# A change to a kernel

A Trainium2 kernel in raw Bass. Each change is traced through the code before it is run; then its result is given, and at the end why.

## The inputs

From the reference program:

~~~python
kernel_name = 'mk_xattn_ffn_d2_seqx_r8_6f5bc6'
~~~

The reference program's inputs, by name, type and shape:

~~~text
x: float32 [4, 256, 256]
ctx_2048: float32 [4, 512, 256]
mask_BxS2_ik0: int32 [4, 512]
L0_xattn_Wq: float32 [256, 256]
L0_xattn_bq: float32 [256]
L0_xattn_Wk: float32 [256, 256]
L0_xattn_bk: float32 [256]
L0_xattn_Wv: float32 [256, 256]
L0_xattn_bv: float32 [256]
L0_xattn_Wo: float32 [256, 256]
L0_xattn_bo: float32 [256]
L0_xattn_ln_gamma: float32 [256]
L0_xattn_ln_beta: float32 [256]
L0_xattn_residual_scale: float32 []
L0_ffn_w_router: float32 [8, 256]
L0_ffn_wg: float32 [8, 640, 256]
L0_ffn_wu: float32 [8, 640, 256]
L0_ffn_wd: float32 [8, 256, 640]
L0_ffn_sg: float32 [2, 640, 256]
L0_ffn_su: float32 [2, 640, 256]
L0_ffn_sd: float32 [2, 256, 640]
L1_xattn_Wq: float32 [256, 256]
L1_xattn_bq: float32 [256]
L1_xattn_Wkv: float32 [256, 512]
L1_xattn_bkv: float32 [512]
L1_xattn_Wp: float32 [256, 256]
L1_xattn_bp: float32 [256]
L1_ffn_Wr: float32 [256, 8]
L1_ffn_Wg: float32 [8, 256, 176]
L1_ffn_Wu: float32 [8, 256, 176]
L1_ffn_Wd: float32 [8, 176, 256]
L1_ffn_Sg: float32 [256, 704]
L1_ffn_Su: float32 [256, 704]
L1_ffn_Sd: float32 [704, 256]
L1_ffn_Wsg: float32 [256, 1]
~~~

## The kernel

This version passes the check below. Parts that the changes do not touch are left out, as marked.

~~~python
from contextlib import ExitStack
import concourse.bass as bass
from concourse import mybir
F32 = mybir.dt.float32
F32R = mybir.dt.float32r
BF16 = mybir.dt.bfloat16
I32 = mybir.dt.int32
ALU = mybir.AluOpType
ACT = mybir.ActivationFunctionType
AX = mybir.AxisListType
P = 128
BATCH, SEQ, KEYS, D = 4, 256, 512, 256
H, HD = 16, 16
NT = BATCH * SEQ // P
NK = BATCH * KEYS // P
KT = KEYS // P
QT = SEQ // P
# ... lines 18 to 20 left out
MAGIC = 1.5 * 2.0 ** 23
LN255 = 5.541263545158426
NE = 8
# ... lines 24 to 50 left out
def setup_block(nc, sh, dram, sem):
    with ExitStack() as ctx:
# ... lines 53 to 58 left out
        with nc.Block() as block:
# ... lines 60 to 66 left out
            def _(act):
# ... lines 68 to 74 left out
                for name, flat, wide in (("k0", sh.w_hi, sh.wk_hi), ("k0", sh.w_lo, sh.wk_lo),
                                         ("q0", sh.w_hi, sh.wq_hi), ("q0", sh.w_lo, sh.wq_lo)):
                    for c in range(C):
                        at = WEIGHTS[name][0] + c * D
                        src = flat[0][:, at:at + D].bitcast(F32)
                        if name == "k0":
                            act.activation(wide[:, c, :, :].rearrange("p k (s d) -> p k s d", d=ROW),
                                           src.rearrange("p (k d) -> p k d", d=ROW).unsqueeze(2).to_broadcast(
                                               [P, H // 2, P // ROW, ROW]), ACT.Copy).then_inc(expanded, 1)
                        else:
                            for i in range(2):
                                act.activation(
                                    wide[:, c, i:H:2, :].rearrange("p k (s i d) -> p k s i d", i=2, d=HD)[:, :, :, i, :],
                                    src.rearrange("p (k i d) -> p k i d", i=2, d=HD)[:, :, i, :].unsqueeze(
                                        2).to_broadcast([P, H // 2, P // ROW, HD]), ACT.Copy).then_inc(expanded, 1)
                act.wait_ge(expanded, 6 * C)
            @block.gpsimd
            def _(pool):
# ... lines 93 to 96 left out
                pool.affine_select(out=sh.ident[:, :], in_=sh.ident[:, :], compare_op=ALU.not_equal, fill=1.0,
                                   base=0, pattern=[[-1, P]], channel_multiplier=1).then_inc(pool_set, 1)
                pool.wait_ge(pool_set, 2)
                pool.tensor_copy(sh.ident_bf[:, :], sh.ident[:, :]).then_inc(pool_set, 1)
# ... lines 101 to 104 left out
            def _(dve):
                step = Chain(dve, dve_set)
                for layer, lo, hi, arrived in ((0, 0, CUT, w0_in), (1, CUT, WCOLS, w1_in)):
# ... lines 108 to 111 left out
                    if layer == 0:
                        dve.sem_inc(w0_split, 1)
# ... lines 114 to 116 left out
                step(dve.tensor_scalar(sh.score_max[:, :, 0], mask_f[:, :], 8 * CLIP, -4 * CLIP, ALU.mult, ALU.add))
# ... lines 118 to 131 left out
def transpose_split_act(act, sh, banks, done, hi_ready):
    for n in range(2 * C):
        half, c = n // C, n % C
        act.wait_ge(done, n + 1)
        act.activation(sh.xt_hi[:, c, half * 512:(half + 1) * 512], banks[n][:, :], ACT.Copy).then_inc(hi_ready, 1)
# ... lines 137 to 144 left out
    last = None
# ... lines 146 to 151 left out
def weight(sh, name, c, lo=0, hi=None):
    at, cols = WEIGHTS[name]
    layer, at = (1, at - CUT) if at >= CUT else (0, at)
# ... lines 155 to 157 left out
def norm_dve(dve, step, source, stats, aggr, rstd, std_asked, std_ready):
    for t in range(NT):
        last = dve.bn_stats(stats[:, t, :], source[:, t, :])
# ... lines 161 to 166 left out
        last = dve.bn_aggr(aggr[:, t, :], stats[:, t, :])
# ... lines 168 to 172 left out
    dve.tensor_scalar(rstd[:, :], aggr[:, :, 1], EPS, None, ALU.add).then_inc(std_asked, 1)
# ... lines 174 to 178 left out
def norm_block(nc, sh, sem, tag, router=None):
    with ExitStack() as ctx:
        def sb(name, shape, dt=F32):
            return ctx.enter_context(nc.sbuf_tensor(f"{name}_{tag}", shape, dt))
# ... lines 183 to 187 left out
        turned, hi_ready, lo_ready = sem(f"turned_{tag}"), sem(f"hi_ready_{tag}"), sem(f"lo_ready_{tag}")
        dve_step, logits_ready = sem(f"dve_step_{tag}"), sem(f"logits_ready_{tag}")
        asked, answered = sem(f"exp_asked_{tag}"), sem(f"exp_ready_{tag}")
        if router:
            wide = NE + 2 if router == "r1" else NE
            scores, work = sb("scores", [P, NT, NE]), sb("work", [P, NT, NE])
# ... lines 194 to 196 left out
        with nc.Block() as block:
            @block.tensor
            def _(pe):
                transpose_split_pe(pe, sh, xn, banks, xn_ready, turned)
# ... lines 201 to 210 left out
            def _(act):
                norm_act(act, rstd, std_asked, std_ready)
                transpose_split_act(act, sh, banks, turned, hi_ready)
                if router:
                    act.wait_ge(asked, 1)
                    act.activation(scores[:, :, :], scores[:, :, :], ACT.Exp,
                                   scale=-1.0 if router == "r0" else 1.0).then_inc(answered, 1)
                    if router == "r1":
                        act.activation(gate[:, :], gate[:, :], ACT.Exp, scale=-1.0).then_inc(answered, 1)
            @block.vector
            def _(dve):
# ... lines 222 to 233 left out
                if router == "r0":
                    dve.tensor_scalar(scores[:, :, :], logits[:, :, :], -87.0, None, ALU.max).then_inc(asked, 1)
                    dve.wait_ge(answered, 1)
                    step(dve.tensor_scalar(scores[:, :, :], scores[:, :, :], 1.0, None, ALU.add))
                    step(dve.reciprocal(scores[:, :, :], scores[:, :, :]))
                else:
                    step(dve.tensor_reduce(best[:, :], logits[:, :, 0:NE], AX.X, ALU.max))
                    step(dve.tensor_scalar(gate[:, :], logits[:, :, NE], -87.0, None, ALU.max))
                    dve.tensor_tensor(scores[:, :, :], logits[:, :, 0:NE], over(best),
                                      ALU.subtract).then_inc(asked, 1)
                    dve.wait_ge(answered, 2)
                    step(dve.tensor_reduce(best[:, :], scores[:, :, :], AX.X, ALU.add))
                    step(dve.reciprocal(best[:, :], best[:, :]))
                    step(dve.tensor_tensor(scores[:, :, :], scores[:, :, :], over(best), ALU.mult))
                    step(dve.tensor_scalar(gate[:, :], gate[:, :], 1.0, None, ALU.add))
                    step(dve.reciprocal(gate[:, :], gate[:, :]))
                priority = sh.priority[:, :].unsqueeze(1).to_broadcast([P, NT, NE])
                step(dve.tensor_copy(work[:, :, :], scores[:, :, :]))
                for turn in range(2):
# ... lines 253 to 256 left out
                    if turn == 0:
                        step(dve.tensor_tensor(sel[:, :, :], order[:, :, :], over(best), ALU.is_equal))
                        step(dve.scalar_tensor_tensor(out=work[:, :, :], in0=sel[:, :, :], scalar=-4.0,
                                                      in1=work[:, :, :], op0=ALU.mult, op1=ALU.add))
                    else:
                        step(dve.tensor_tensor(order[:, :, :], order[:, :, :], over(best), ALU.is_equal))
                        step(dve.tensor_tensor(sel[:, :, :], sel[:, :, :], order[:, :, :], ALU.add))
                step(dve.tensor_tensor(scores[:, :, :], scores[:, :, :], sel[:, :, :], ALU.mult))
                if router == "r0":
                    step(dve.tensor_reduce(best[:, :], scores[:, :, :], AX.X, ALU.add))
                    step(dve.reciprocal(best[:, :], best[:, :]))
                    step(dve.tensor_tensor(sh.comb[:, :, 1:NE + 1, 0], scores[:, :, :], over(best), ALU.mult))
                    step(dve.memset(sh.comb[:, :, NE + 1:FFN0.experts + 1, 0], 1.0))
                else:
                    step(dve.tensor_copy(sh.comb[:, :, 1:NE + 1, 0], scores[:, :, :]))
# ... lines 272 to 274 left out
def attention0_block(nc, sh, dram, sem):
    W = QT * P
    QUADS = H // 4
    FILLS = 4
    with ExitStack() as ctx:
        def sb(name, shape, dt=F32):
            return ctx.enter_context(nc.sbuf_tensor(name, shape, dt))
# ... lines 282 to 289 left out
        proj = [ctx.enter_context(nc.psum_tensor(f"proj{i}", [P, 512], F32)) for i in range(2)]
        score = [ctx.enter_context(nc.psum_tensor(f"score0_{i}", [P, 4, W], F32)) for i in range(2)]
# ... lines 292 to 294 left out
        score_done, clip_done, exp_done, pv_done = sem("score_done"), sem("clip_done"), sem("exp_done"), sem("pv_done")
        probs_set, init, outs_done, recip_done = sem("probs_set"), sem("init0"), sem("outs_done"), sem("recip_done")
        v_done, v_free, turn_done, turn_free = sem("v_done"), sem("v_free"), sem("turn_done0"), sem("turn_free")
        with nc.Block() as block:
# ... lines 299 to 305 left out
            def _(pool):
                def split(n):
                    pool.tensor_scalar(ctx_hi[:, :, :], ctx_raw[:, :, :], 1.0, 0.0, ALU.mult,
                                       ALU.add).then_inc(ctx_hi_done, 1)
# ... lines 310 to 316 left out
                with pool.Fori(0, BATCH) as b:
                    pool.wait_ge(ctx_in, 16 * b + 32)
                    pool.wait_ge(proj_done, FILLS * (QUADS * b + QUADS))
                    pool.sem_inc(ctx_turn, 1)
                    split(b + 1)
            @block.tensor
            def _(pe):
                def fill(n, quad, tokens):
                    bank = proj[n % 2]
                    if n < 2:
                        for j in range(2):
                            head = 4 * quad + 2 * n + j
                            last = three_pass(
                                pe, bank[:, j * W:(j + 1) * W],
                                lambda c: (sh.wq_hi[:, c, head, :], sh.wq_lo[:, c, head, :]),
                                lambda c: (sh.xt_hi[:, c, tokens], sh.xt_lo[:, c, tokens]), start=True, stop=True)
                    else:
                        pair = 2 * quad + n - 2
                        last = three_pass(
                            pe, bank[:, :], lambda c: (sh.wk_hi[:, c, pair, :], sh.wk_lo[:, c, pair, :]),
                            lambda c: (ctx_hi[:, c, :], ctx_lo[:, c, :]), start=True, stop=True)
                    last.then_inc(proj_done, 1)
# ... lines 339 to 346 left out
                def scores(par, i):
                    for h in range(4):
                        last = pe.matmul(score[i % 2][:, h, :], keys[par][:, h // 2, i * P:(i + 1) * P],
                                         queries[par][:, h, :], start=True, stop=True)
                    last.then_inc(score_done, 1)
                def weigh(group, quad, i):
                    pe.wait_ge(exp_done, 4 * group + i + 3)
                    for h in range(4):
                        last = pe.matmul(out[quad % 2][h * ROW:(h + 1) * ROW, 0:W],
                                         values[quad // 2][:, i, quad % 2 * 4 + h, :],
                                         probs[i][:, h, :], start=i == 0, stop=i == KT - 1, skip_group_check=True)
                    last.then_inc(pv_done, 1)
                def turn_outputs(group):
# ... lines 360 to 362 left out
                    last.then_inc(turn_done, 1)
                pe.sem_inc(turn_done, 1)
                for n in range(FILLS):
# ... lines 366 to 369 left out
                    fill(n, 0, slice(0, W))
# ... lines 371 to 373 left out
                scores(0, 0)
                pe.wait_ge(v_free, 1)
                fill(0, 1, slice(0, W))
                pe.wait_ge(init, 5)
                pe.wait_ge(probs_set, 2)
                with pe.Fori(0, BATCH) as b:
# ... lines 380 to 383 left out
                    for g in range(QUADS):
                        group, par = QUADS * b + g, g % 2
                        for i in range(3):
                            pe.wait_ge(clip_done, 4 * group + i + 2)
                            scores(par, i + 1)
# ... lines 389 to 394 left out
                            fill(i + 1, (g + 1) % QUADS, tokens(1))
                            if i < 2:
                                weigh(group - 1, (g - 1) % QUADS, i + 2)
                            else:
                                weigh(group, g, 0)
# ... lines 400 to 402 left out
                        else:
                            fill(0, (g + 2) % QUADS, tokens(2))
                        weigh(group, g, 1)
                        pe.wait_ge(proj_free, FILLS * (group + 1) + 4)
                        pe.wait_ge(clip_done, 4 * group + 5)
                        scores(1 - par, 0)
                        turn_outputs(group - 1)
                        if g % 2:
                            pe.wait_ge(v_free, 2 * b + g // 2 + 2)
                            fill(0, (g + 2) % QUADS, tokens(2))
                last = BATCH * QUADS - 1
                weigh(last, QUADS - 1, 2)
                weigh(last, QUADS - 1, 3)
# ... lines 416 to 418 left out
            def _(act):
                def high(group, par, n, quad):
                    act.wait_ge(proj_done, FILLS * group + n + 1)
                    if n < 2:
                        for j in range(2):
                            head = 4 * quad + 2 * n + j
                            ins = act.activation(queries[par][:, 2 * n + j, :], proj[n % 2][:, j * W:(j + 1) * W],
                                                 ACT.Identity, bias=sh.bias_q0[:, head:head + 1])
                    else:
                        pair = 2 * quad + n - 2
                        ins = act.activation(keys[par][:, n - 2, :], proj[n % 2][:, :], ACT.Identity,
                                             bias=sh.bias_k0[:, pair:pair + 1])
                    ins.then_inc(proj_hi, 1)
                def copy_outputs(group, par):
                    act.wait_ge(pv_done, 4 * group + 8)
                    act.wait_ge(turn_done, group + 2)
                    act.activation(outs[:, :], out[par][:, 0:W], ACT.Copy).then_inc(outs_done, 1)
# ... lines 436 to 438 left out
                with act.Fori(0, BATCH) as b:
                    for g in range(QUADS):
                        group, par = QUADS * b + g, g % 2
                        for i in range(KT):
# ... lines 443 to 449 left out
                            act.wait_ge(pv_done, 4 * group + i + 1)
                            act.activation(probs[i][:, :, :], clipped[i % 2][:, :, :], ACT.Exp,
                                           scale=HD ** -0.5).then_inc(exp_done, 1)
# ... lines 453 to 457 left out
            def _(dve):
                def low(group, par, n, quad):
                    dve.wait_ge(proj_hi, FILLS * group + n + 1)
                    if n < 2:
                        rows = slice(2 * ROW, 4 * ROW)
                        for j in range(2):
                            head, dst = 4 * quad + 2 * n + j, queries[par][rows, 2 * n + j, :]
                            ins = dve.scalar_tensor_tensor(
                                out=dst, in0=proj[n % 2][rows, j * W:(j + 1) * W],
                                scalar=sh.bias_q0[rows, head:head + 1], in1=dst.bitcast(F32),
                                op0=ALU.add, op1=ALU.subtract)
                    else:
                        pair = 2 * quad + n - 2
                        for slot in (1, 3):
                            rows = slice(slot * ROW, (slot + 1) * ROW)
                            dst = keys[par][rows, n - 2, :]
                            ins = dve.scalar_tensor_tensor(
                                out=dst, in0=proj[n % 2][rows, :], scalar=sh.bias_k0[rows, pair:pair + 1],
                                in1=dst.bitcast(F32), op0=ALU.add, op1=ALU.subtract)
                    ins.then_inc(proj_free, 1)
                def take_values(half, count):
                    dve.wait_ge(v_done, count)
                    at = ROWS["bv0"] + half * P
                    bias = sh.rows[:, at:at + P].rearrange("p (h d) -> p h d", h=H // 2)
                    dve.tensor_tensor(
                        values[half][:, :, :, 0:HD],
                        proj[0][:, :].rearrange("p (k h d) -> p k h d", k=KT, h=H // 2),
                        bias.unsqueeze(1).to_broadcast([P, KT, H // 2, HD]), ALU.add).then_inc(v_free, 1)
                def finish(group, batch, quad):
                    dve.wait_ge(turn_done, group + 3)
                    turned = proj[1][:, 0:QT * P].rearrange("p (t h d) -> p t h d", t=QT, h=4)
                    dve.reciprocal(recip[:, :, :], turned[:, :, :, HD]).then_inc(recip_done, 1)
                    dve.wait_ge(recip_done, group + 2)
                    dve.tensor_tensor(
                        sh.heads[:, bass.ds(batch * QT, QT), quad * 4 * HD:(quad + 1) * 4 * HD].rearrange(
                            "p t (h d) -> p t h d", h=4),
                        turned[:, :, :, 0:HD], recip[:, :, :].unsqueeze(3).to_broadcast([P, QT, 4, HD]),
                        ALU.mult).then_inc(turn_free, 1)
                for i in range(2):
                    dve.memset(values[i][:, :, :, :], 0.0).then_inc(init, 1)
                dve.memset(out[1][:, 0:W], 0.0).then_inc(init, 1)
                dve.wait_ge(init, 3)
                for i in range(2):
                    dve.memset(values[i][:, :, :, HD:HD + 1], 1.0).then_inc(init, 1)
                dve.wait_ge(init, 5)
                dve.sem_inc(clip_done, 2)
                dve.sem_inc(exp_done, 2)
                dve.sem_inc(pv_done, 2)
                dve.sem_inc(turn_free, 1)
# ... lines 507 to 509 left out
                with dve.Fori(0, BATCH) as b:
                    for g in range(QUADS):
                        group, par = QUADS * b + g, g % 2
                        for i in range(KT):
                            dve.wait_ge(score_done, 4 * group + i + 1)
                            dve.wait_ge(exp_done, 4 * group + i + 1)
                            dve.tensor_scalar(clipped[i % 2][:, :, :], score[i % 2][:, :, :],
# ... lines 517 to 532 left out
def project_block(nc, sh, sem, tag, name):
    with ExitStack() as ctx:
        def sb(n, shape, dt=F32):
            return ctx.enter_context(nc.sbuf_tensor(f"{n}_{tag}", shape, dt))
# ... lines 537 to 540 left out
        ready, turned, hi_ready, lo_ready = (sem(f"{n}_{tag}") for n in ("ready", "turned", "hi_ready", "lo_ready"))
        out_done, dve_step = sem(f"out_done_{tag}"), sem(f"dve_step_{tag}")
        std_asked, std_ready = sem(f"std_asked_{tag}"), sem(f"std_ready_{tag}")
        with nc.Block() as block:
            @block.tensor
            def _(pe):
                transpose_split_pe(pe, sh, sh.heads, banks, ready, turned)
# ... lines 548 to 558 left out
            def _(act):
                transpose_split_act(act, sh, banks, turned, hi_ready)
# ... lines 561 to 563 left out
            def _(dve):
                dve.sem_inc(ready, 8)
# ... lines 566 to 569 left out
                for t in range(NT):
                    dve.wait_ge(out_done, t // 2 + 1)
                    got = outs[t // 2][:, (t % 2) * D:(t % 2 + 1) * D]
                    if name == "o0":
                        step(dve.scalar_tensor_tensor(out=delta[:, t, :], in0=got, scalar=sh.rs[:, 0:1],
                                                      in1=sh.rs_bo[:, :], op0=ALU.mult, op1=ALU.add))
                    else:
                        step(dve.tensor_tensor(delta[:, t, :], got, row("bp1"), ALU.add))
                        step(dve.tensor_tensor(sh.x[:, t, :], sh.x[:, t, :], delta[:, t, :], ALU.add))
                if name == "o0":
                    norm_dve(dve, step, delta, stats, aggr, rstd, std_asked, std_ready)
                    for t in range(NT):
# ... lines 582 to 584 left out
                        step(dve.tensor_tensor(delta[:, t, :], delta[:, t, :], row("beta"), ALU.add))
                        step(dve.tensor_tensor(sh.x[:, t, :], sh.x[:, t, :], delta[:, t, :], ALU.add))
def ffn_block(nc, sh, dram, sem, ffn):
    w, S, E, tag = ffn.width, ffn.steps, ffn.experts, ffn.name
# ... lines 589 to 591 left out
    with ExitStack() as ctx:
        def sb(n, shape, dt=F32):
            return ctx.enter_context(nc.sbuf_tensor(f"{n}_{tag}", shape, dt))
# ... lines 595 to 614 left out
        with nc.Block() as block:
# ... lines 616 to 623 left out
            def _(pool):
# ... lines 625 to 628 left out
                pool.sem_inc(split_done, S)
                with pool.Fori(0, E) as e:
                    for k in range(S):
                        pool.wait_ge(raw_in[k], 32 * e + 32)
                        pool.wait_ge(down_done, e * U + 2 * k + 3)
                        pool.sem_inc(pool_turn, 1)
                        for part, (raw, hi, lo) in enumerate((
# ... lines 636 to 638 left out
                            pool.tensor_scalar(hi, raw, 1.0, 0.0, ALU.mult, ALU.add).then_inc(pool_step, 1)
# ... lines 640 to 644 left out
            def _(pe):
# ... lines 646 to 660 left out
                pe.sem_inc(down_done, U)
# ... lines 662 to 692 left out
            def _(dve):
                def add(e, half):
                    dve.wait_ge(down_done, U + e * U + half)
                    for t in range(half * TH, (half + 1) * TH):
                        dve.scalar_tensor_tensor(
                            out=sh.x[:, t, :], in0=y[t // 2][:, (t % 2) * D:(t % 2 + 1) * D],
                            scalar=sh.comb[:, t, e, :], in1=sh.x[:, t, :], op0=ALU.mult, op1=ALU.add).then_inc(added, 1)
                dve.sem_inc(hid_ready, 1)
                dve.wait_ge(y_zeroed, 1)
                with dve.Fori(0, E) as e:
                    for u in range(U):
# ... lines 704 to 712 left out
                        if u in (0, 1):
                            add(e, u)
                dve.wait_ge(down_done, U + E * U + 1)
                for t in range(NT):
                    dve.scalar_tensor_tensor(
                        out=sh.x[:, t, :], in0=y[t // 2][:, (t % 2) * D:(t % 2 + 1) * D],
                        scalar=sh.comb[:, t, E, :], in1=sh.x[:, t, :], op0=ALU.mult, op1=ALU.add).then_inc(added, 1)
                dve.wait_ge(added, NT * (E + 1))
def keys1_block(nc, sh, dram, sem):
    with ExitStack() as ctx:
        def sb(n, shape, dt=F32):
            return ctx.enter_context(nc.sbuf_tensor(f"{n}_k1", shape, dt))
        KH = KT * H
        ctx_raw = sb("ctx_raw", [P, C, KEYS])
        ctx_hi, ctx_lo = sb("ctx_hi", [P, C, KEYS], F32R), sb("ctx_lo", [P, C, KEYS], F32R)
        keys, scaled, parts = sb("keys", [P, KH, HD]), sb("scaled", [P, KH, HD]), sb("parts", [P, KH, HD])
        scale, inverse = sb("scale", [P, KH]), sb("inverse", [P, KH])
        stage = sb("stage", [P, KH, 4, HD], BF16)
# ... lines 731 to 734 left out
        turn = [ctx.enter_context(nc.psum_tensor(f"turn{i}_k1", [P, 8 * P], BF16)) for i in range(2)]
# ... lines 736 to 738 left out
        stage_done, turned, stacked = sem("stage_done_k1"), sem("turned_k1"), sem("stacked_k1")
# ... lines 740 to 742 left out
        with nc.Block() as block:
# ... lines 744 to 749 left out
            def _(pool):
                pool.sem_inc(ctx_split, 1)
                with pool.Fori(0, BATCH + 1) as b:
                    pool.wait_ge(ctx_in, 16 * b + 16)
                    pool.wait_ge(kv_done, KT * b + 1)
                    pool.sem_inc(pool_turn, 1)
                    pool.tensor_scalar(ctx_hi[:, :, :], ctx_raw[:, :, :], 1.0, 0.0, ALU.mult,
                                       ALU.add).then_inc(ctx_hi_done, 1)
# ... lines 758 to 764 left out
            def _(pe):
                pe.sem_inc(kv_done, 1)
                pe.sem_inc(turned, 1)
# ... lines 768 to 775 left out
                with pe.Fori(0, BATCH) as b:
                    project(b + 1)
                    pe.wait_ge(stage_done, b + 1)
                    for n in range(TB):
                        pe.wait_ge(stacked, b * TB + n + 1)
                        for j in range(2 * KT):
                            hp, kt = 2 * n + j // KT, j % KT
                            at = kt * H + 2 * hp
                            last = pe.transpose(turn[n % 2][:, j * P:(j + 1) * P],
                                                stage[:, at:at + 2, :, :].rearrange("p h a d -> p (h a d)"),
                                                sh.ident_bf[:, :])
                        last.then_inc(turned, 1)
            @block.scalar
            def _(act):
                act.sem_inc(stacked, 2)
                with act.Fori(0, BATCH) as b:
                    for n in range(TB):
                        act.wait_ge(turned, b * TB + n + 2)
                        act.activation(sh.k_stack[:, 2 * n:2 * n + 2, bass.ds(b * KEYS, KEYS)],
                                       turn[n % 2][:, :].rearrange("p (h k) -> p h k", h=2),
                                       ACT.Copy).then_inc(stacked, 1)
            @block.vector
            def _(dve):
                def over(tile):
                    return tile[:, :].unsqueeze(2).to_broadcast([P, KH, HD])
                dve.memset(stage[:, :, 3, :], 0.0).then_inc(stage_set, 1)
                dve.wait_ge(stage_set, 1)
                dve.sem_inc(kv_read, KT)
                with dve.Fori(0, BATCH) as b:
# ... lines 805 to 810 left out
                    for kt in range(KT):
                        dve.wait_ge(kv_done, b * KT + kt + 2)
                        dve.tensor_tensor(keys[:, kt * H:(kt + 1) * H, :].rearrange("p h d -> p (h d)"),
                                          kv[kt][:, 0:D], sh.rows[:, ROWS["bk1"]:ROWS["bk1"] + D], ALU.add)
                        dve.tensor_tensor(values[:, b * KT + kt, :], kv[kt][:, D:2 * D],
                                          sh.rows[:, ROWS["bv1"]:ROWS["bv1"] + D], ALU.add).then_inc(kv_read, 1)
# ... lines 817 to 821 left out
                    step(dve.tensor_scalar(scaled[:, :, :], scaled[:, :, :], MAGIC, -MAGIC, ALU.add, ALU.add))
                    step(dve.tensor_tensor(scaled[:, :, :], scaled[:, :, :], over(scale), ALU.mult))
                    dve.wait_ge(turned, b * TB + 1)
                    step(dve.tensor_copy(stage[:, :, 0, :], scaled[:, :, :]))
                    step(dve.tensor_tensor(parts[:, :, :], scaled[:, :, :], stage[:, :, 0, :], ALU.subtract))
                    step(dve.tensor_copy(stage[:, :, 1, :], parts[:, :, :]))
                    step(dve.tensor_tensor(stage[:, :, 2, :], parts[:, :, :], stage[:, :, 1, :], ALU.subtract))
                    assert n == STEPS
                    dve.sem_inc(stage_done, 1)
                vstep = Chain(dve, sem("v_step"))
                dve.tensor_reduce(v_most[:, :], values[:, :, :].rearrange("p k j -> p j k"), AX.X, ALU.max,
                                  apply_absolute_value=True).then_inc(v_asked, 1)
                dve.wait_ge(v_answered, 1)
                vstep(dve.tensor_scalar(sh.v_scale[:, :], v_all[:, :], 1.0 / 127.0, 1e-8, ALU.mult, ALU.max))
                vstep(dve.reciprocal(v_inverse[:, :], sh.v_scale[:, :]))
                vstep(dve.tensor_tensor(values[:, :, :], values[:, :, :],
                                        v_inverse[:, :].unsqueeze(1).to_broadcast([P, NK, D]), ALU.mult))
                vstep(dve.tensor_scalar(sh.v_int[:, :, :], values[:, :, :], MAGIC, -MAGIC, ALU.add, ALU.add))
def queries1_block(nc, sh, sem):
    with ExitStack() as ctx:
        def sb(n, shape, dt=F32):
            return ctx.enter_context(nc.sbuf_tensor(f"{n}_q1", shape, dt))
        TH = NT * H
        queries = sh.heads[:, :, :].rearrange("p t (h d) -> p (t h) d", h=H)
        inverse = sb("inverse", [P, TH])
        stage = sb("stage", [P, TH, 4, HD], BF16)
        bank = [ctx.enter_context(nc.psum_tensor(f"q_bank{i}", [P, 512], F32)) for i in range(4)]
        turn = [ctx.enter_context(nc.psum_tensor(f"turn{i}_q1", [P, 8 * P], BF16)) for i in range(2)]
        q_done, staged, turned, stacked = sem("q_done"), sem("staged_q1"), sem("turned_q1"), sem("stacked_q1")
        dve_step = sem("dve_step_q1")
        with nc.Block() as block:
            @block.tensor
            def _(pe):
                for t in range(NT):
                    cols = slice(t * P, (t + 1) * P)
                    last = three_pass(pe, bank[t // 2][:, (t % 2) * D:(t % 2 + 1) * D],
                                      lambda c: (sh.xt_hi[:, c, cols], sh.xt_lo[:, c, cols]),
                                      lambda c: weight(sh, "q1", c), start=True, stop=True)
                    if t % 2:
                        last.then_inc(q_done, 1)
                pe.wait_ge(staged, 1)
                for n in range(TH // 16):
                    if n >= 2:
                        pe.wait_ge(stacked, n - 1)
                    for j in range(8):
                        pair = 8 * n + j
                        last = pe.transpose(turn[n % 2][:, j * P:(j + 1) * P],
                                            stage[:, 2 * pair:2 * pair + 2, :, :].rearrange("p h a d -> p (h a d)"),
                                            sh.ident_bf[:, :])
                    last.then_inc(turned, 1)
            @block.scalar
            def _(act):
                for n in range(TH // 16):
                    act.wait_ge(turned, n + 1)
                    act.activation(sh.q_stack[:, 8 * n:8 * n + 8, :],
                                   turn[n % 2][:, :].rearrange("p (h k) -> p h k", h=8),
                                   ACT.Copy).then_inc(stacked, 1)
            @block.vector
            def _(dve):
                step = Chain(dve, dve_step)
                for t in range(NT):
                    dve.wait_ge(q_done, t // 2 + 1)
                    step(dve.scalar_tensor_tensor(
                        out=sh.heads[:, t, :],
                        in0=bank[t // 2][:, (t % 2) * D:(t % 2 + 1) * D], scalar=HD ** -0.5,
                        in1=sh.bq1_scaled[:, :], op0=ALU.mult, op1=ALU.add))
                scale = sh.q_scale[:, :, 0]
                step(dve.tensor_reduce(scale, queries[:, :, :], AX.X, ALU.max, apply_absolute_value=True))
                step(dve.tensor_scalar(scale, scale, 1.0 / 127.0, 1e-8, ALU.mult, ALU.max))
                step(dve.reciprocal(inverse[:, :], scale))
                step(dve.tensor_scalar(sh.q_scale_neg[:, :, 0], scale, -1.0, None, ALU.mult))
                step(dve.tensor_tensor(queries[:, :, :], queries[:, :, :],
                                       inverse[:, :].unsqueeze(2).to_broadcast([P, TH, HD]), ALU.mult))
                step(dve.memset(stage[:, :, 3, :], 0.0))
                for part in range(3):
                    step(dve.tensor_scalar(stage[:, :, part, :], queries[:, :, :], MAGIC, -MAGIC, ALU.add, ALU.add))
                dve.sem_inc(staged, 1)
def attention1_block(nc, sh, sem):
    HK = NK * P // 2
    KH = NK // 2
    HALVES = 2 * H
    LOOK, SCORE = 5, 2
    SLOTS = 4
# ... lines 905 to 912 stand in the diff
        offset = sb("offset", [P, SLOTS, 1])
        sums = sb("sums", [P, 2, HALVES, 1])
        total, raw = sb("total", [P, H]), sb("raw", [P, H, HD])
        queue = sb("queue", [P, H, P], BF16)
        look = ctx.enter_context(nc.psum_tensor("look", [P, HK], F32))
        score = [ctx.enter_context(nc.psum_tensor(f"score1_{i}", [P, HK], F32)) for i in range(2)]
        turn = ctx.enter_context(nc.psum_tensor("turn_a1", [P, HK], BF16))
        out = ctx.enter_context(nc.psum_tensor("out_a1", [P, D], F32))
        look_done, most_done, offset_done = sem("look_done"), sem("most_done"), sem("offset_done")
        score_done, exp_done, round_done = sem("score_done_a1"), sem("exp_done_a1"), sem("round_done")
        turn_done, copy_done, pv_done = sem("turn_done"), sem("copy_done"), sem("pv_done_a1")
        tile_read, init, top_done, fin_step = sem("tile_read"), sem("init_a1"), sem("top_done"), sem("fin_step")
        queue_turn, queue_ready, queue_set = sem("queue_turn"), sem("queue_ready"), sem("queue_set")
        HB = 4
        BLOCKS = H // HB
        def tile_of(t, n):
            return (t + n // HALVES) % NT if n >= HALVES else t
        with nc.Block() as block:
            @block.tensor
            def _(pe):
                def scores(bank, n):
                    h, c = n % HALVES // 2, n % 2
                    for j in range(HK // 512):
                        last = pe.matmul(bank[:, j * 512:(j + 1) * 512], queue[:, h, :],
                                         sh.k_stack[:, h // 2, c * HK + j * 512:c * HK + (j + 1) * 512],
                                         start=True, stop=True)
                    return last
                def weigh(n):
                    h, c = n % HALVES // 2, n % 2
                    for k in range(KH):
                        last = pe.matmul(out[:, h * HD:(h + 1) * HD], turned[n % 4][:, k * P:(k + 1) * P],
                                         sh.v_int[:, c * KH + k, h * HD:(h + 1) * HD],
# ... lines 945 to 950 stand in the diff
                        pe.wait_ge(most_done, v)
                    scores(look, v).then_inc(look_done, 1)
# ... lines 953 to 996 stand in the diff
                    h, c = n % HALVES // 2, n % 2
                    v = t * HALVES + n
                    act.wait_ge(score_done, v + 1)
                    if c == 0:
                        act.wait_ge(offset_done, t * H + n // 2 + 1)
# ... lines 1002 to 1008 stand in the diff
                for v in range(SCORE):
# ... lines 1010 to 1017 stand in the diff
                def reduce(t, n):
                    h, c = n % HALVES // 2, n % 2
                    dve.wait_ge(look_done, t * HALVES + n + 1)
                    dve.tensor_reduce(most[:, c:c + 1], look[:, :], AX.X, ALU.max).then_inc(most_done, 1)
                    if c == 1:
                        dve.wait_ge(most_done, t * HALVES + n + 1)
                        dve.tensor_tensor(top[:, :], most[:, 0:1], most[:, 1:2], ALU.max).then_inc(top_done, 1)
                        dve.wait_ge(top_done, t * H + n // 2 + 1)
                        dve.tensor_scalar(offset[:, h % SLOTS, :], top[:, :],
                                          sh.q_scale_neg[:, tile_of(t, n) * H + h, :], LN255, ALU.mult,
                                          ALU.add).then_inc(offset_done, 1)
                def finish(slot, tile, steps, tiles):
                    own = sums[:, slot, :, 0].rearrange("p (h c) -> p h c", c=2)
                    heads = sh.heads[:, tile, :].rearrange("p (h d) -> p h d", h=H)
                    dve.tensor_reduce(total[:, :], own, AX.X, ALU.add).then_inc(fin_step, 1)
                    dve.tensor_copy(raw[:, :, :], out[:, :].rearrange("p (h d) -> p h d", h=H)).then_inc(tile_read, 1)
                    dve.wait_ge(fin_step, steps + 1)
                    dve.reciprocal(total[:, :], total[:, :]).then_inc(fin_step, 1)
                    dve.wait_ge(fin_step, steps + 2)
                    dve.wait_ge(tile_read, tiles)
                    dve.tensor_tensor(raw[:, :, :], raw[:, :, :],
                                      total[:, :].unsqueeze(2).to_broadcast([P, H, HD]), ALU.mult).then_inc(fin_step, 1)
                    dve.wait_ge(fin_step, steps + 3)
# ... lines 1041 to 1060 stand in the diff
    stored = sem("stored")
    with nc.Block() as block:
        @block.sync
        def _(sp):
            sp.dma_start(out, sh.x[:, :, :]).then_inc(stored, 16)
            sp.wait_ge(stored, 16)
def build_program(nc, dram, out):
    with ExitStack() as ctx:
        def sb(name, shape, dt=F32):
            return ctx.enter_context(nc.sbuf_tensor(name, shape, dt))
        def sem(name):
            return ctx.enter_context(nc.semaphore(name))
        sh = Shared()
        sh.x, sh.heads = sb("x", [P, NT, D]), sb("heads", [P, NT, D])
        w1_hi, w1_lo = sb("w1_hi", [P, WCOLS - CUT], F32R), sb("w1_lo", [P, WCOLS - CUT], F32R)
        sh.xt_hi, sh.xt_lo = sb("xt_hi", [P, C, NT * P], F32R), sb("xt_lo", [P, C, NT * P], F32R)
        sh.rows, sh.rs, sh.rs_bo = sb("rows", [P, len(ROWS) * D]), sb("rs", [P, 1]), sb("rs_bo", [P, D])
        sh.bq1_scaled = sb("bq1_scaled", [P, D])
        sh.bias_q0, sh.bias_k0 = sb("bias_q0", [P, H]), sb("bias_k0", [P, H // 2])
        sh.score_max, sh.score_min = sb("score_max", [P, NK, 1]), sb("score_min", [P, 1])
        sh.ident, sh.ident_bf, sh.priority = sb("ident", [P, P]), sb("ident_bf", [P, P], BF16), sb("priority", [P, NE])
        sh.comb = sb("comb", [P, NT, FFN1.experts + 1, 1])
        with ExitStack() as first:
            w0_hi = first.enter_context(nc.sbuf_tensor("w0_hi", [P, CUT], F32R))
            w0_lo = first.enter_context(nc.sbuf_tensor("w0_lo", [P, CUT], F32R))
            sh.w_hi, sh.w_lo = (w0_hi, w1_hi), (w0_lo, w1_lo)
            sh.wq_hi, sh.wq_lo, sh.wk_hi, sh.wk_lo = (
                first.enter_context(nc.sbuf_tensor(n, [P, C, heads, P], F32R))
                for n, heads in (("wq_hi", H), ("wq_lo", H), ("wk_hi", H // 2), ("wk_lo", H // 2)))
            setup_block(nc, sh, dram, sem)
            norm_block(nc, sh, sem, "n0")
            attention0_block(nc, sh, dram, sem)
            project_block(nc, sh, sem, "o0", "o0")
            norm_block(nc, sh, sem, "n1", "r0")
        ffn_block(nc, sh, dram, sem, FFN0)
        norm_block(nc, sh, sem, "n2")
        with ExitStack() as second:
            def sb2(name, shape, dt=F32):
                return second.enter_context(nc.sbuf_tensor(name, shape, dt))
            sh.k_stack = sb2("k_stack", [P, H // 2, NK * P], BF16)
            sh.v_int, sh.v_scale = sb2("v_int", [P, NK, D], BF16), sb2("v_scale", [P, D])
            keys1_block(nc, sh, dram, sem)
            sh.q_stack = sb2("q_stack", [P, NT * H // 2, P], BF16)
            sh.q_scale, sh.q_scale_neg = sb2("q_scale", [P, NT * H, 1]), sb2("q_scale_neg", [P, NT * H, 1])
            queries1_block(nc, sh, sem)
            attention1_block(nc, sh, sem)
        project_block(nc, sh, sem, "p1", "p1")
        norm_block(nc, sh, sem, "n3", "r1")
        ffn_block(nc, sh, dram, sem, FFN1)
        store_block(nc, sh, out, sem)
def _chunked(np, w):
    return w.reshape(C, P, -1).transpose(1, 0, 2).reshape(P, -1)
def _slots(np, gate, up, down, width):
    n = gate.shape[1] // width
    gu = np.stack([gate, up]).reshape(2, C, P, n, width).transpose(3, 2, 0, 1, 4).reshape(n, P, 2 * C * width)
    return gu, down.reshape(n, width, D)
def _layout(np, a):
    T = {"x": a["x"].reshape(BATCH * SEQ, D)}
    T["ctx"] = a["ctx_2048"].transpose(0, 2, 1).reshape(BATCH, C, P, KEYS).transpose(0, 2, 1, 3)
    T["mask"] = a["mask_BxS2_ik0"].reshape(NK, P).T
    r1 = np.zeros((D, NE + 2), a["L1_ffn_Wr"].dtype)
    r1[:, :NE], r1[:, NE:NE + 1] = a["L1_ffn_Wr"], a["L1_ffn_Wsg"]
    parts = {
        "q0": a["L0_xattn_Wq"].T, "k0": a["L0_xattn_Wk"].T,
        "v0": a["L0_xattn_Wv"].T, "o0": a["L0_xattn_Wo"].T, "r0": a["L0_ffn_w_router"].T,
        "kv1": a["L1_xattn_Wkv"], "q1": a["L1_xattn_Wq"], "p1": a["L1_xattn_Wp"], "r1": r1,
    }
    T["weights"] = np.concatenate([_chunked(np, parts[n]) for n in WEIGHTS], axis=1)
    T["rows"] = np.concatenate([a["L0_xattn_bv"], a["L0_xattn_bo"], a["L0_xattn_ln_gamma"], a["L0_xattn_ln_beta"],
                                a["L1_xattn_bq"], a["L1_xattn_bkv"], a["L1_xattn_bp"]])[None, :]
    bq = np.zeros((H // 2, 2, P // ROW, 2, HD), a["L0_xattn_bq"].dtype)
    for i in range(2):
        bq[:, i, :, i, :] = a["L0_xattn_bq"].reshape(H // 2, 2, 1, HD)[:, i]
    T["bq0"] = bq.reshape(H, P).T
    T["bk0"] = np.tile(a["L0_xattn_bk"].reshape(H // 2, 1, 2 * HD), (1, P // ROW, 1)).reshape(H // 2, P).T
    T["rs"] = a["L0_xattn_residual_scale"].reshape(1, 1)
    slots = [_slots(np, g.T, u.T, d.T, FFN0.width) for n in (("L0_ffn_wg", "L0_ffn_wu", "L0_ffn_wd"),
                                                             ("L0_ffn_sg", "L0_ffn_su", "L0_ffn_sd"))
             for g, u, d in zip(*(a[k] for k in n))]
    T["gu_f0"], T["d_f0"] = (np.concatenate([s[i] for s in slots]) for i in range(2))
# ... lines 1141 to 1157 left out
~~~

## The check

Each version is built for the chip and then run in the instruction-level simulator with its race detector on. The run must end, and the outputs must be finite and agree with the reference within bounds. A version can fail by a data race, a semaphore race, a deadlock, NaN or inf, wrong values, a read of memory that it has not written, or a refusal by the build. The simulator fills memory that was never written with NaN and refuses most reads of bytes that still belong to an earlier tile.

## Change 1, to the kernel above

~~~diff
--- before.py
+++ after.py
@@ -905,8 +905,8 @@
     with ExitStack() as ctx:
         def sb(n, shape, dt=F32):
             return ctx.enter_context(nc.sbuf_tensor(f"{n}_a1", shape, dt))
-        exps = [sb(f"exps{i}", [P, HK]) for i in range(2)]
-        rounded = [sb(f"rounded{i}", [P, HK], BF16) for i in range(2)]
+        exps = [sb(f"exps{i}", [P, HK]) for i in range(4)]
+        rounded = [sb(f"rounded{i}", [P, HK], BF16) for i in range(4)]
         turned = [sb(f"turned{i}", [P, HK], BF16) for i in range(4)]
         most = sb("most", [P, 2])
         top = sb("top", [P, 1])
@@ -945,6 +945,11 @@
                                          start=c == 0 and k == 0, stop=c == 1 and k == KH - 1,
                                          skip_group_check=True)
                     last.then_inc(pv_done, 1)
+                def transposes(n):
+                    for k in range(KH):
+                        last = pe.transpose(turn[:, k * P:(k + 1) * P], rounded[n % 4][:, k * P:(k + 1) * P],
+                                            sh.ident_bf[:, :])
+                    last.then_inc(turn_done, 1)
                 pe.wait_ge(queue_ready, 2)
                 for v in range(LOOK):
                     if v:
@@ -953,44 +958,52 @@
                 for v in range(SCORE):
                     scores(score[v], v).then_inc(score_done, 1)
                 warm_up(pe, out[:, :], queue[:, 0, :], sh.k_stack[:, 0, 0:D], 24)
+                pe.wait_ge(init, 4)
                 with pe.Fori(0, NT) as t:
                     for n in range(HALVES):
-                        c, v = n % 2, t * HALVES + n
+                        v = t * HALVES + n
+                        pe.wait_ge(exp_done, v + 1)
+                        scores(score[n % 2], n + SCORE).then_inc(score_done, 1)
                         pe.wait_ge(most_done, v + LOOK)
                         if (n + LOOK) % (2 * HB) == 0:
                             pe.wait_ge(queue_ready, 2 * (t * BLOCKS + (n + LOOK) // (2 * HB) + 1))
                         scores(look, n + LOOK).then_inc(look_done, 1)
                         pe.wait_ge(round_done, v + 1)
                         pe.wait_ge(copy_done, v + 1)
-                        for k in range(KH):
-                            last = pe.transpose(turn[:, k * P:(k + 1) * P], rounded[c][:, k * P:(k + 1) * P],
-                                                sh.ident_bf[:, :])
-                        last.then_inc(turn_done, 1)
-                        scores(score[c], n + SCORE).then_inc(score_done, 1)
-                        if n == 2:
+                        transposes(n - 1)
+                        if n == 3:
                             pe.wait_ge(tile_read, t + 1)
                             weigh(0)
-                        if n != 1:
-                            weigh(n - 1)
+                        if n != 2:
+                            weigh(n - 2)
+                pe.wait_ge(round_done, NT * HALVES + 1)
                 pe.wait_ge(copy_done, NT * HALVES + 1)
+                transposes(HALVES - 1)
+                weigh(HALVES - 2)
+                pe.wait_ge(copy_done, NT * HALVES + 2)
                 weigh(HALVES - 1)
             @block.gpsimd
             def _(pool):
-                def fill(tile, k):
+                def fill(tile, k, round_of_fills):
                     for i in range(2):
                         rows = slice(4 * HD * i, 4 * HD * i + 3 * HD)
                         pool.tensor_copy(queue[rows, k * HB + i:(k + 1) * HB:2, :],
                                          sh.q_stack[rows, bass.ds((tile * H + k * HB) // 2, HB // 2), :]).then_inc(
                             queue_ready, 1)
+                    pool.wait_ge(queue_ready, 2 * (round_of_fills * BLOCKS + k + 1))
                 pool.memset(queue[:, :, :], 0.0).then_inc(queue_set, 1)
                 pool.wait_ge(queue_set, 1)
                 for k in range(BLOCKS):
-                    fill(0, k)
+                    fill(0, k, 0)
+                pool.sem_inc(round_done, 1)
                 with pool.Fori(0, NT) as t:
-                    for k in range(BLOCKS):
-                        pool.wait_ge(score_done, t * HALVES + (k + 1) * 2 * HB)
+                    for n in range(HALVES):
+                        pool.wait_ge(exp_done, t * HALVES + n + 1)
                         pool.sem_inc(queue_turn, 1)
-                        fill((t + 1) % NT, k)
+                        pool.tensor_scalar(rounded[n % 4][:, :], exps[n % 4][:, :], MAGIC, -MAGIC, ALU.add,
+                                           ALU.add).then_inc(round_done, 1)
+                        if n % (2 * HB) == 2 * HB - 1:
+                            fill((t + 1) % NT, n // (2 * HB), t + 1)
             @block.scalar
             def _(act):
                 def exp(t, n):
@@ -1002,7 +1015,7 @@
                     if n == HALVES:
                         act.wait_ge(tile_read, t + 1)
                     slot = (t + n // HALVES) % 2
-                    act.activation(exps[c][:, :], score[c][:, :], ACT.Exp, bias=offset[:, h % SLOTS, :],
+                    act.activation(exps[n % 4][:, :], score[c][:, :], ACT.Exp, bias=offset[:, h % SLOTS, :],
                                    scale=sh.q_scale[:, tile_of(t, n) * H + h, :],
                                    accum_out=sums[:, slot, n % HALVES, :]).then_inc(exp_done, 1)
                 act.sem_inc(copy_done, 1)
@@ -1010,8 +1023,9 @@
                     exp(0, v)
                 with act.Fori(0, NT) as t:
                     for n in range(HALVES):
-                        act.wait_ge(turn_done, t * HALVES + n + 1)
-                        act.activation(turned[n % 4][:, :], turn[:, :], ACT.Copy).then_inc(copy_done, 1)
+                        if n % 2:
+                            act.wait_ge(turn_done, t * HALVES + n + 1)
+                            act.activation(turned[(n - 1) % 4][:, :], turn[:, :], ACT.Copy).then_inc(copy_done, 1)
                         exp(t, n + SCORE)
             @block.vector
             def _(dve):
@@ -1041,20 +1055,24 @@
                     dve.tensor_tensor(heads, raw[:, :, :], sh.v_scale[:, :].rearrange("p (h d) -> p h d", h=H),
                                       ALU.mult).then_inc(fin_step, 1)
                 dve.memset(sums[:, :, :, :], 1.0).then_inc(init, 1)
+                dve.memset(turned[2][:, :], 0.0).then_inc(init, 1)
                 dve.memset(turned[3][:, :], 0.0).then_inc(init, 1)
-                dve.wait_ge(init, 2)
+                dve.memset(rounded[3][:, :], 0.0).then_inc(init, 1)
+                dve.wait_ge(init, 4)
                 for v in range(LOOK):
                     reduce(0, v)
                 with dve.Fori(0, NT) as t:
                     for n in range(HALVES):
-                        dve.wait_ge(exp_done, t * HALVES + n + 1)
-                        dve.tensor_scalar(rounded[n % 2][:, :], exps[n % 2][:, :], MAGIC, -MAGIC, ALU.add,
-                                          ALU.add).then_inc(round_done, 1)
+                        if n % 2 == 0:
+                            dve.wait_ge(turn_done, t * HALVES + n + 1)
+                            dve.tensor_copy(turned[(n - 1) % 4][:, :], turn[:, :]).then_inc(copy_done, 1)
                         reduce(t, n + LOOK)
-                        if n == 1:
-                            dve.wait_ge(pv_done, t * HALVES + 1)
+                        if n == 2:
+                            dve.wait_ge(pv_done, t * HALVES + 2)
                             finish((t + 1) % 2, (t + NT - 1) % NT, 4 * t, t + 1)
-                dve.wait_ge(pv_done, NT * HALVES + 1)
+                dve.wait_ge(turn_done, NT * HALVES + 1)
+                dve.tensor_copy(turned[(HALVES - 1) % 4][:, :], turn[:, :]).then_inc(copy_done, 1)
+                dve.wait_ge(pv_done, NT * HALVES + 2)
                 finish((NT + 1) % 2, NT - 1, 4 * NT, NT + 1)
                 dve.wait_ge(fin_step, 4 * NT + 4)
 def store_block(nc, sh, out, sem):
~~~

### Trace

1. Hunks, all in `attention1_block`.
- `exps` and `rounded` go from 2 to 4 buffers, indexed `n % 4`.
- New `transposes(n)` writes PSUM `turn` from `rounded[n % 4]` and increments `turn_done`.
- PE loop: waits `init >= 4`; `scores(score[n % 2], ...)` moves first, behind `exp_done >= v+1`; the transposes lag by one, `weigh` by two; new tail.
- Pool: takes over the rounding (`round_done`, pre-incremented by 1); `fill` moves inside the `n` loop and ends with a `queue_ready` wait; the `score_done` wait before `fill` is removed.
- ACT: the exp writes `exps[n % 4]`; `turn` is copied on odd n only.
- DVE: two more memsets; copies `turn` on even n; `finish` moves to n == 2; tail copy.

2. Constants. NT = 8, NK = 16, HK = 1024, KH = 8, HALVES = 32, BLOCKS = 4, v = 0..255. Since 32 % 4 = 0, `n % 4` equals `v % 4`. Growth per partition: 2×4096 + 2×2048 = 12288 bytes. The total needs WCOLS and FFN constants that are left out, so no sum is formed. PSUM is unchanged. Pool's `tensor_scalar` has SBUF operands only, fp32 in and bf16 out. DVE's new copy has one PSUM input, a bf16 read, which is legal.

3. Counters. Call half-step j's products exp j, round j. `exp_done` = j+1 after exp j. `round_done` = j+2 after round j (pre-increment). `turn_done` = v+1 after trip v's transposes, which carry round v−1. `copy_done` starts at 1; the copy of trip v makes it v+2.

4. `score[n % 2]`. PE at v overwrites with score v+2 after `exp_done >= v+1`, meaning exp v has read that bank. Exp v+2 waits `score_done >= v+3`, which is this very increment. Both directions are closed.

5. `rounded` read. PE at v waits `round_done >= v+1`, i.e. round v−1 complete, and transposes `rounded[(v-1) % 4]`. At v = 0 that is `rounded[3]`, written by the memset and covered by `pe.wait_ge(init, 4)`. Tail: `round_done >= 257` is round 255, in buffer 3 = 31 % 4.

6. `rounded` overwrite. Can round j hit a buffer still being transposed? Round j−4 is transposed at PE trip j−3. Pool waits exp j. A copy waits `turn_done`; PE trip j−2 waits `copy_done >= j-1`, the copy of trip j−3, which waited for those transposes. But score j is issued at trip j−2 before that wait, so the chain needs another link. For odd j, ACT waited `turn_done >= j-1` at trip j−2 before exp j: closed. For even j, ACT's last wait was at trip j−3, `turn_done >= j-2`, which is exactly trip j−3's transposes: closed. Round 3 against the memset and trip 0: ACT trip 1 waits `turn_done >= 2` before exp 3.

7. `exps` overwrite. Exp j writes the buffer round j−4 reads. From step 6, ACT has seen at least trip j−3's `turn_done`, and PE waited `round_done >= j-2` (round j−4 complete) before those transposes. The even case is tight but holds.

8. `copy_done` now has two incrementers. Can a wait be met by the wrong one? Copy v waits `turn_done >= v+1`; those transposes waited `copy_done >= v+1`, i.e. copy v−1 complete. So increments are totally ordered across ACT and DVE, and each value has one source. ACT's pre-increment precedes trip 0's transposes, hence DVE's copy 0. The same chain keeps ACT, DVE and PE off the `turn` bank at the same time. Tail: PE waits 257 (copy 255, ACT), transposes (`turn_done` 257), DVE copies, `copy_done` 258 releases `weigh(31)`.

9. `turned`. Copy v writes `turned[(v-1) % 4]` with round v−1. `weigh(n-2)` at trip v reads round v−2, written by copy v−1, which `copy_done >= v+1` covers. At n = 3, `weigh(0)` then `weigh(1)` use copies 1 and 2. Overwrite: copy v replaces round v−5, weighed at trip v−3, or at trip 3 for round 0, which is replaced by copy 5. Both precede trip v's transposes, and the Trainium skill page "TensorE: Matmul & The Clock Gate" states that matmuls end in program order. At t = 0, `weigh(-2)` and `weigh(-1)` read `turned[2]` (memset) and `turned[3]`; trip 0 reads only `turned[2]`, while copy 0 writes `turned[3]` with zeros.

10. `out` and `finish`. `pv_done` per tile: n = 0, 1, then 2 at n = 3, then 28: 32. DVE at n = 2 waits `t*32 + 2`, both `weigh(30)` and `weigh(31)` of the previous tile. PE's next write waits `tile_read >= t+1`. At t = 0, `weigh(-2)` has c = 0 and starts a group on zeros; `finish` reads `out` after `warm_up`, whose body is left out. The dummy result in tile 7 is rewritten by the last `finish` at `pv_done >= 258` = 256 + 2. `sums` slot: exp at n == 32 runs at trip 30 and waits `tile_read >= t+1`; `finish` at trip 2 needs exp 31 of the previous tile, seen via rounds, transposes and `pv_done`.

11. `queue` refill, the removed wait. Block k holds steps 8k..8k+7. Pool fills after waiting exp 8k+7, which waited `score_done` for score 8k+7; looks for that block came earlier on PE. All readers are complete. Readers of the new data: look v+5 waits `queue_ready`; at n = 27 it needs 2(4t+5), fill k = 0 of round t+1, done at Pool trip 7. At n = 3 it needs 2(4t+2). The score for step 32 is issued at trip 30, after that wait. Counts reach 8 + 64 = 72; the largest PE wait, t = 7, n = 27, is 66.

12. Pool's own wait: `2*(round*4 + k + 1)` gives 2, 4, 6, 8, then 10 for round 1, k = 0, matching its increments. The Trainium skill page "GPSIMD Engine Reference" warns that consecutive Pool instructions are no barrier between cores; the two copies write rows 0–47 and 64–111, and rounds four apart are ordered through exp and PE waits.

13. Deadlock? PE at v needs exp v, `most_done` v+5, round v−1, copy v−1. Exp v is issued at ACT trip v−2, needing score v and `turn_done` of trip ≤ v−2, plus `offset` from reduce ≤ v+1 (DVE trip v−4). Reduce v+4 sits at DVE trip v−1, needing look v+4 from PE trip v−1. `finish` at DVE trip 2 needs PE trip 1. Every need points backwards. `offset` slots: reduce v+5 overwrites the head used by exps v−4 and v−3; look v+5 follows `exp_done >= v+1`.

14. Weighing. No fault was found. The riskiest new access is exp j overwriting `exps[j % 4]` for even j, closed by ACT's `turn_done` wait one trip earlier together with `pe.wait_ge(round_done, v + 1)`. The remaining risks are the 12 KiB of SBUF and Pool's rounding arithmetic, on which the Trainium skill says only that the elementwise path is fp32. The forecast is a pass.

Verdict before the run: it passes the check (chance of passing: 77 in 100).

### Result

The version failed with a data race.

~~~text
RaceCondition: Serialization hazard (Pool instruction with Q7 core 4 reading SBUF partitions 64-79 then Pool instruction with Q7 core 0 reading SBUF partitions 64-79): the earlier instruction is Pool instruction #265 and engine Pool is only synchronized with Pool instructions through #262 when the current instruction issues; two Q7 cores both reading, or both writing, the same 16 SBUF partitions at the same time can corrupt data and hang the Pool engine (seen on trn2 hardware). Make the Pool engine wait for the earlier instruction's completion before it issues the current one.
Earlier instruction:
I-4250 :  PL TensorScalarPtr out=[dt.bfloat16@rounded3_a1_set:[[1024, 128], [1, 1024]]] in=[dt.float32@exps3_a1_set:[[1024, 128], [1, 1024]], 12582912, -12582912] op0=AluOpType.add reverse0=False op1=AluOpType.add reverse1=False apply_transpose=False is_tensor_scalar_addr=False is_scalar_tensor_tensor=False is_tensor_tensor_scan=False negate_second_output=False  update:S[round_done]++1
Current instruction:
I-4266 :  PL TensorCopy out=[dt.bfloat16@queue_a1_set+131200:[[2048, 48], [256, 2], [1, 128]]] in=[dt.bfloat16@q_stack_set:R[Pool_tmp_4271][[8192, 48], [1, 256]]]  update:S[queue_ready]++1
~~~

## Trying a fix

The earlier instruction is the rounding into `rounded[3]` from `exps[3]`, all 128 partitions, so Q7 core 4 reads partitions 64-79. The current one is a `fill` copy: output offset 131200 = 64 × 2048 + 128 is row 64, head 1, hence i = 1, k = 0. Counted from its start partition, core 0 reads 64-79. Change 1 put the rounding directly before `fill` at n = 7, and no Pool wait covers that rounding; `exp_done` covers only ACT. Step 12 compared the two copies with each other, never the rounding with them. All four refills share the slip. A repair must wait for the round's completion: `round_done` is 1 + (t * HALVES + n + 1) then. The wait belongs before `fill`, since the `queue_ready` wait at its end already covers the reverse order.

~~~diff
--- before.py
+++ after.py
@@ -1004,4 +1004,5 @@
                                            ALU.add).then_inc(round_done, 1)
                         if n % (2 * HB) == 2 * HB - 1:
+                            pool.wait_ge(round_done, t * HALVES + n + 2)
                             fill((t + 1) % NT, n // (2 * HB), t + 1)
             @block.scalar
~~~

The wait asks for 9, 17, 25 and 33 in the first tile and 257 at the last step, exactly the counts that Pool's own increments reach, so all earlier roundings have ended before either copy issues and no deadlock arises. It uses no memory. The two copies read rows 0-47 and 64-111, which do not meet. What remains is a second fault hidden behind this stop, in the later `turn` handoffs or the rounding values. Chance of passing: 83 in 100.

The patched version passed the check.

The run confirms that the wait before `fill` removes the reported hazard and that no other fault shows in this check; the patched version was not run on a chip. It is a cure, at the price of the overlap between the rounding and the i = 0 copy. "`exp_done` covers only ACT" is false: at n = 7 it also orders Pool's rounds through 4, by way of `turn_done` and `round_done`, but not round 7. No other printed place needs the wait.

## Why change 1 failed

The rule comes from the message: two Q7 cores must not both read, or both write, the same 16 partitions at once. Cores are counted from an instruction's start partition, so the rounding and the i = 1 copy use different cores on the same rows. Before the change, Pool's compute instructions in this block were the memset and the fills; each row range of the fills always had the same start, and `queue_set` ordered the memset before them.

The message reports corruption and hangs seen on trn2.

The trace in hindsight. Step 12 went wrong: "the two copies write rows 0–47 and 64–111, and rounds four apart are ordered through exp and PE waits". It compared copy with copy and round with round, never the rounding with the copies of the `fill` after it, although it had just cited the warning that consecutive Pool instructions are no barrier between cores.

The printed code showed an asymmetry. The diff adds `pool.wait_ge(queue_ready, 2 * (round_of_fills * BLOCKS + k + 1))` at the end of `fill`, which orders the copies before the next rounding, yet nothing ordered that last rounding before the copies. Step 12 checked that wait's values but not its purpose. The patched version supplies the other direction.

The `round_done` count of step 3, on which the patch's wait rests, holds. Step 14 was false: a fault was there although it wrote "No fault was found", exp j overwriting `exps[j % 4]` was not the riskiest new access, and its remaining risks, the SBUF growth and Pool's rounding arithmetic, left out the order of Pool's own instructions.

To carry over. When work is moved onto Pool beside existing Pool instructions, check each pair that both read, or both write, the same 16 partitions from different start partitions, even on different tensors, and that no completion wait orders, neither directly nor through other engines. The pair need not be adjacent: here the i = 0 copy stands between the two instructions of the message. Look for a completion wait in both orders of the pair.
